# A change to a kernel

A Trainium2 kernel in Tile for eight cores. Each change is traced through the code before it is run; then its result is given, and at the end why.

## The inputs

From the reference program:

~~~python
kernel_name = 'mk_sandwich_d1_jaxref_r8_64f40e'
~~~

The reference program's inputs, by name, type and shape, before any split over the cores:

~~~text
L0_attn_x: bfloat16 [32, 256, 128]
L0_attn_Wq: bfloat16 [128, 128]
L0_attn_bq: bfloat16 [128]
L0_attn_Wk: bfloat16 [128, 128]
L0_attn_bk: bfloat16 [128]
L0_attn_Wv: bfloat16 [128, 128]
L0_attn_bv: bfloat16 [128]
L0_attn_Wo: bfloat16 [128, 128]
L0_attn_bo: bfloat16 [128]
L0_ffn_gamma_x: bfloat16 [128]
L0_ffn_gamma_slot: bfloat16 [128]
L0_ffn_slot_embeds: bfloat16 [8, 64, 128]
L0_ffn_w1: bfloat16 [128, 512]
L0_ffn_w2: bfloat16 [512, 128]
~~~

## The kernel

This version passes the check below.

~~~python
import numpy as np
import ml_dtypes
import concourse.bass as bass
from concourse import mybir
BF = mybir.dt.bfloat16
F32 = mybir.dt.float32
ACTF = mybir.ActivationFunctionType
ALU = mybir.AluOpType
AX = mybir.AxisListType
LN_EPS = 1e-5
RMS_EPS = 1e-12
LAG = 3
def input_shard_spec():
    return {"L0_attn_x": (("core_a", "core_b", "hbm"), None, None)}
def _consts():
    p = np.arange(128)
    c32, c4 = np.arange(32), np.arange(4)
    parts = {
        "ident": np.eye(128),
        "b128": (p[:, None] // 8 == p[None, :] // 8),
        "smask": ((p[:, None] // 8) % 4 == c32[None, :] // 8),
        "bi": (p[:, None] // 32 == c32[None, :] // 8),
        "cm": (p[:, None] % 32 <= c32[None, :]),
        "lt": (p[:, None] // 32 < c4[None, :]),
    }
    off, cols = {}, 0
    for k, v in parts.items():
        off[k] = (cols, v.shape[1])
        cols += v.shape[1]
    arr = np.concatenate([v.astype(np.float32) for v in parts.values()], axis=1).astype(ml_dtypes.bfloat16)
    fp = [((p[:, None] // 8) % 4 == c4[None, :]), (p[:, None] // 32 == c4[None, :])]
    return arr, off, np.concatenate([f.astype(np.float32) for f in fp], axis=1)
def bc(ap, n, axis=1):
    shp = list(ap.shape)
    shp.insert(axis, n)
    return ap.unsqueeze(axis).broadcast_to(shp)
def pipeline(gens, lag):
    gens = list(gens)
    tick, live = 0, [True] * len(gens)
    while any(live):
        for i, g in enumerate(gens):
            if live[i] and tick >= i * lag:
                try:
                    next(g)
                except StopIteration:
                    live[i] = False
        tick += 1
def kernel(tc, ins, outs):
    nc = tc.nc
    V, S, G, PE = nc.vector, nc.scalar, nc.gpsimd, nc.tensor
    x = ins["L0_attn_x"]
    out = outs[0]
    NB = 4
    T = 8
    carr, coff, farr = _consts()
    cd = nc.inline_tensor(carr, name="cbf")
    fd = nc.inline_tensor(farr, name="cf32")
    def mm(o, lhsT, rhs, start, stop, pos=None):
        PE.matmul(o, lhsT=lhsT, rhs=rhs, start=start, stop=stop, tile_position=pos, skip_group_check=True)
    with (
        tc.sbuf_pool(name="const", bufs=1) as cp,
        tc.sbuf_pool(name="work", bufs=3) as wp,
        tc.psum_pool(name="psum", bufs=8) as ps,
    ):
        def one(name, dt=F32, cols=512):
            return ps.tile([128, cols], dt, name=name, tag="bank")
        S.preload_act_table_set("natural_log_exp_and_others")
        x_sb = cp.tile([128, T, 128], BF, name="x_sb")
        xr = x.rearrange("b (p s) d -> p b (s d)", p=128)
        xs = x_sb[:].rearrange("p (b s) d -> p b (s d)", s=2)
        cb = cp.tile([128, carr.shape[1]], BF, name="cb")
        cf = cp.tile([128, farr.shape[1]], F32, name="cf")
        wqkvo = cp.tile([128, 4, 128], BF, name="wqkvo")
        colb = cp.tile([128, 8], BF, name="colb")
        rowb = cp.tile([1, 2, 128], BF, name="rowb")
        se = cp.tile([128, 4, 128], BF, name="se")
        w1 = cp.tile([128, 512], BF, name="w1")
        w2 = cp.tile([128, 4, 128], BF, name="w2")
        nc.sync.dma_start(out=xs[:, 0:2, :], in_=xr[:, 0:2, :])
        nc.sync.dma_start(out=cb[:], in_=cd[:, :])
        for i, w in enumerate(["Wq", "Wk", "Wv", "Wo"]):
            nc.sync.dma_start(out=wqkvo[:, i, :], in_=ins["L0_attn_" + w][:, :])
        nc.sync.dma_start(out=xs[:, 2:4, :], in_=xr[:, 2:4, :])
        for i, n in enumerate(["L0_attn_bq", "L0_attn_bk", "L0_attn_bv", "L0_ffn_gamma_x", "L0_ffn_gamma_slot"]):
            G.dma_start(out=colb[:, i : i + 1], in_=ins[n].rearrange("(p o) -> p o", o=1))
            if i == 1:
                G.dma_start(out=cf[:], in_=fd[:, :])
                G.dma_start(out=rowb[:, 0, :], in_=ins["L0_attn_bk"].rearrange("(o d) -> o d", o=1))
        G.dma_start(out=rowb[:, 1, :], in_=ins["L0_attn_bo"].rearrange("(o d) -> o d", o=1))
        nc.sync.dma_start(out=se[:], in_=ins["L0_ffn_slot_embeds"].rearrange("e t d -> (e t) d").rearrange("(k p) d -> p k d", p=128))
        nc.sync.dma_start(out=w1[:], in_=ins["L0_ffn_w1"][:, :])
        nc.sync.dma_start(out=w2[:], in_=ins["L0_ffn_w2"].rearrange("(k p) d -> p k d", p=128))
        def C(name):
            o, n = coff[name]
            return cb[:, o : o + n]
        ident, b128, smask, bi, cm, lt = (C(k) for k in ["ident", "b128", "smask", "bi", "cm", "lt"])
        hm4, gm4 = cf[:, 0:4], cf[:, 4:8]
        eps = cp.tile([128, 1], F32, name="eps")
        V.memset(eps[:], LN_EPS)
        ones = cp.tile([128, 128], BF, name="ones")
        V.memset(ones[:], 1.0)
        zrow = cp.tile([1, 512], BF, name="zrow")
        V.memset(zrow[:], 0.0)
        mhalf = cp.tile([128, 2], F32, name="mhalf")
        V.memset(mhalf[:], -0.5)
        def tl(shape, name, dt=BF):
            return cp.tile(shape, dt, name=name)
        xT = tl([128, 2, 512], "xT")
        QT = tl([128, 2, 512], "QT")
        KT = tl([128, 2, 512], "KT")
        Kexp = tl([128, 2, 16, 4, 32], "Kexp")
        Qg = tl([128, 2, 4, 512], "Qg")
        Kn = tl([128, T, 128], "Kn")
        Vn = tl([128, T, 128], "Vn")
        V2 = tl([128, 2, 16, 32], "V2")
        Vblk = tl([128, 2, 16, 4, 4, 8], "Vblk")
        Sc = tl([128, 2, 16, 32], "Sc")
        A = tl([128, 2, 4, 512], "A")
        QK = tl([128, 2, 512], "QK")
        attnT = tl([128, 2, 512], "attnT")
        x1 = tl([128, T, 128], "x1")
        xh = tl([128, T, 129], "xh")
        V.memset(xh[:, :, 128:129], 1.0)
        xhT = tl([128, 2, 512], "xhT")
        Dm = tl([128, NB, 2, 512], "Dm")
        CT = tl([128, NB, 4, 256], "CT")
        slT = tl([128, NB, 512], "slT")
        Pb = tl([128, NB, 4, 132], "Pb")
        V.memset(Pb[:, :, :, 128:132], 1.0)
        def rsq(dst, src, bias, scale=1.0):
            S.activation(dst, src, ACTF.Ln, bias=bias, scale=scale)
            S.activation(dst, dst, ACTF.Exp, scale=-0.5)
        WT = tl([128, 4, 128], "WT")
        WvP = tl([128, 4, 4, 8], "WvP")
        bq = tl([128, 2], "bq", F32)
        WoT = tl([128, 128], "WoT")
        brow = tl([1, 128], "brow")
        def attn_weights():
            pw = one("pw", BF, 1024)
            for i in range(3):
                PE.transpose(pw[:, i * 128 : (i + 1) * 128], wqkvo[:, i, :], ident)
            S.copy(WT[:, 0:3, :].rearrange("p a b -> p (a b)"), pw[:, 0:384])
            G.tensor_copy(bq[:], colb[:, 0:2])
            G.tensor_copy(WvP[:], WT[:, 2, :].rearrange("p (g h d) -> p h g d", g=4, h=4))
        def out_weights():
            pw = one("pw2", BF, 1024)
            PE.transpose(pw[:, 0:128], wqkvo[:, 3, :], ident)
            S.copy(WT[:, 3, :], pw[:, 0:128])
            wsum = tl([128, 1], "wsum", F32)
            V.reduce_sum(wsum[:], WT[:, 3, :], axis=AX.X)
            V.tensor_scalar(wsum[:], wsum[:], 1.0 / 128, None, op0=ALU.mult)
            V.tensor_scalar(WoT[:], WT[:, 3, :], wsum[:], None, op0=ALU.subtract)
            bsum = tl([1, 1], "bsum", F32)
            V.reduce_sum(bsum[:], rowb[:, 1, :], axis=AX.X)
            V.tensor_scalar(bsum[:], bsum[:], 1.0 / 128, None, op0=ALU.mult)
            boc = tl([1, 128], "boc", F32)
            V.tensor_scalar(boc[:], rowb[:, 1, :], bsum[:], None, op0=ALU.subtract)
            pbr = one("pbr")
            mm(pbr[0:1, 0:128], colb[:, 2:3], WoT[:], True, True)
            V.tensor_tensor(brow[:], pbr[0:1, 0:128], boc[:], op=ALU.add)
        w1g = tl([128, 512], "w1g")
        w2c = tl([128, 4, 128], "w2c")
        seT = tl([128, 512], "seT")
        def ffn_weights():
            gc = tl([128, 2], "gc", F32)
            G.tensor_copy(gc[:], colb[:, 3:5])
            gcol = tl([128, 1], "gcol", F32)
            G.tensor_scalar(gcol[:], gc[:, 0:1], gc[:, 1:2], float(np.sqrt(128.0)), op0=ALU.mult, op1=ALU.mult)
            ss = tl([128, 4], "ss", F32)
            junk = tl([128, 4, 128], "junk")
            for k in range(4):
                S.activation(junk[:, k, :], se[:, k, :], ACTF.Square, accum_out=ss[:, k : k + 1])
            V.tensor_scalar(ss[:], ss[:], RMS_EPS * RMS_EPS, None, op0=ALU.max)
            sr = tl([128, 4], "sr", F32)
            rsq(sr[:], ss[:], 0.0)
            sen = tl([128, 4, 128], "sen")
            for k in range(4):
                G.tensor_scalar(sen[:, k, :], se[:, k, :], sr[:, k : k + 1], 1.0, op0=ALU.mult, op1=ALU.mult)
            yield
            pt = one("pt", BF, 1024)
            for k in range(4):
                PE.transpose(pt[:, k * 128 : (k + 1) * 128], sen[:, k, :], ident)
            V.tensor_scalar(seT[:], pt[:, 0:512], gcol[:], None, op0=ALU.mult)
            yield
            G.tensor_scalar(w1g[:], w1[:], gc[:, 0:1], 1.0, op0=ALU.mult, op1=ALU.mult)
            w2s = tl([128, 4], "w2s", F32)
            V.reduce_sum(w2s[:], w2[:], axis=AX.X)
            V.tensor_scalar(w2s[:], w2s[:], -1.0 / 128, None, op0=ALU.mult)
            for k in range(4):
                G.tensor_scalar(w2c[:, k, :], w2[:, k, :], 1.0, w2s[:, k : k + 1], op0=ALU.mult, op1=ALU.add)
        def flat(ap):
            return ap.rearrange("p a b -> p (a b)")
        def attn(u):
            ts_ = range(4 * u, 4 * u + 4)
            st = wp.tile([128, 4, 6], F32, name="st")
            mv = wp.tile([128, 4, 2], F32, name="mv")
            for i, t in enumerate(ts_):
                V.bn_stats(st[:, i, :], x_sb[:, t, :])
            for i, t in enumerate(ts_):
                V.bn_aggr(mv[:, i, :], st[:, i, :])
            r1 = wp.tile([128, 4], F32, name="r1")
            rsq(r1[:], mv[:, :, 1], eps[:])
            nm = wp.tile([128, 4], F32, name="nm")
            G.tensor_scalar(nm[:], mv[:, :, 0], -1.0, 1.0, op0=ALU.mult, op1=ALU.mult)
            xn = wp.tile([128, 4, 128], BF, name="xn")
            for i, t in enumerate(ts_):
                V.tensor_scalar(xn[:, i, :], x_sb[:, t, :], mv[:, i, 0:1], r1[:, i : i + 1], op0=ALU.subtract, op1=ALU.mult)
            yield
            pt = one("pt", BF, 1024)
            for i in range(4):
                PE.transpose(pt[:, i * 128 : (i + 1) * 128], xn[:, i, :], ident)
            S.copy(xT[:, u, :].rearrange("p (b q s) -> p b s q", b=2, s=2), pt[:, 0:512].rearrange("p (b s q) -> p b s q", b=2, s=2))
            yield
            xb = xT[:, u, :]
            pk = one("pk")
            mm(pk[:], WT[:, 1, :], xb, True, True)
            S.activation(KT[:, u, :], pk[:], ACTF.Exp, bias=bq[:, 1:2])
            pq = one("pq")
            mm(pq[:], WT[:, 0, :], xb, True, True)
            S.activation(QT[:, u, :], pq[:], ACTF.Exp, bias=bq[:, 0:1])
            yield
            kt3 = KT[:, u, :].rearrange("p (c j) -> p c j", j=32)
            for h in range(4):
                V.tensor_scalar(Kexp[:, u, :, h, :], kt3, hm4[:, h : h + 1], None, op0=ALU.mult)
            for g in range(4):
                G.tensor_scalar(Qg[:, u, g, :], QT[:, u, :], gm4[:, g : g + 1], 1.0, op0=ALU.mult, op1=ALU.mult)
            pkn = one("pkn")
            mm(pkn[:], ones[0:1, :], bc(rowb[:, 0, :], 4), True, False)
            pvn = one("pvn")
            for i in range(4):
                xt = xb[:, i * 128 : (i + 1) * 128]
                mm(pkn[:, i * 128 : (i + 1) * 128], xt, WT[:, 1, :], False, True)
                mm(pvn[:, i * 128 : (i + 1) * 128], xt, WT[:, 2, :], True, True)
            S.activation(flat(Kn[:, 4 * u : 4 * u + 4, :]), pkn[:], ACTF.Exp)
            S.copy(flat(Vn[:, 4 * u : 4 * u + 4, :]), pvn[:])
            pv = one("pv")
            for c in range(16):
                for h in range(4):
                    mm(pv[32 * h : 32 * h + 32, c * 32 : (c + 1) * 32], xb[:, c * 32 : (c + 1) * 32], WvP[:, h, :, :], True, True, (0, 32 * h))
            S.copy(flat(V2[:, u, :, :]), pv[:])
            yield
            pas = [one("pa") for _ in range(4)]
            for c in range(16):
                for g in range(4):
                    mm(
                        pas[g][:, c * 32 : (c + 1) * 32],
                        Kexp[32 * g : 32 * g + 32, u, c, :, :].rearrange("p a b -> p (a b)"),
                        QT[32 * g : 32 * g + 32, u, c * 32 : (c + 1) * 32],
                        True, True, (32 * g, 0))
            for g in range(4):
                V.tensor_tensor(
                    A[:, u, g, :].rearrange("p (c i) -> p c i", i=32),
                    pas[g][:].rearrange("p (c i) -> p c i", i=32), bc(cm, 16), op=ALU.mult)
            yield
            v2 = V2[:, u, :, :].rearrange("p c (g d) -> p (c g) d", d=8)
            for h in range(4):
                V.tensor_scalar(Vblk[:, u, :, :, h, :].rearrange("p c g d -> p (c g) d"), v2, gm4[:, h : h + 1], None, op0=ALU.mult)
            pst = one("pst")
            mm(pst[:], zrow[:, 0:128], zrow[:], True, False)
            for i in (1, 3):
                for g in range(4):
                    gs = slice(32 * g, 32 * g + 32)
                    mm(pst[gs, i * 128 : (i + 1) * 128], Kn[:, 4 * u + i - 1, gs], bc(Vn[:, 4 * u + i - 1, gs], 4), False, False, (0, 32 * g))
            for c in (3, 2, 1):
                for i, t in enumerate(ts_):
                    for g in range(4):
                        gs = slice(32 * g, 32 * g + 32)
                        mm(pst[gs, i * 128 + c * 32 : i * 128 + (c + 1) * 32], Kn[0 : 32 * c, t, gs], Vn[0 : 32 * c, t, gs], False, True, (0, 32 * g))
            pk1 = one("pk1")
            for i, t in enumerate(ts_):
                odd = i % 2
                o = pk1[:, 4 * i : 4 * i + 4]
                if odd:
                    mm(o, Kn[:, t - 1, :], ones[:, 0:4], True, False)
                mm(o, Kn[:, t, :], lt, not odd, True)
            V.tensor_tensor(Sc[:, u, :, :], pst[:].rearrange("p (c k) -> p c k", k=32), bc(smask, 16), op=ALU.mult)
            V.tensor_tensor(
                QK[:, u, :].rearrange("p (c i) -> p c i", i=32),
                QT[:, u, :].rearrange("p (c i) -> p c i", i=32),
                bc(pk1[:, 0:16], 32, 2), op=ALU.mult)
            yield
            pd = one("pd")
            mm(pd[:], b128, QK[:, u, :], True, False)
            for g in range(4):
                mm(pd[32 * g : 32 * g + 32, :], bi, A[:, u, g, :], False, True, (0, 32 * g))
            rd = wp.tile([128, 512], F32, name="rd")
            S.activation(rd[:], pd[:], ACTF.Ln)
            S.activation(rd[:], rd[:], ACTF.Exp, scale=-1.0)
            yield
            pn = one("pn")
            mm(pn[:], zrow[:, 0:128], zrow[:], True, False)
            for c in range(16):
                for g in range(4):
                    o = pn[32 * g : 32 * g + 32, c * 32 : (c + 1) * 32]
                    if c % 8:
                        mm(o, Sc[:, u, c, :], Qg[:, u, g, c * 32 : (c + 1) * 32], False, False, (0, 32 * g))
                    mm(o, Vblk[:, u, c, g, :, :].rearrange("p h d -> p (h d)"), A[:, u, g, c * 32 : (c + 1) * 32], False, True, (0, 32 * g))
            V.tensor_tensor(
                attnT[:, u, :].rearrange("p (b s q) -> p b q s", b=2, s=2),
                pn[:].rearrange("p (b q s) -> p b q s", b=2, s=2),
                rd[:].rearrange("p (b q s) -> p b q s", b=2, s=2), op=ALU.mult)
            yield
            py = one("py")
            mm(py[:], ones[0:1, :], bc(brow[:], 4), True, False)
            for i in range(4):
                mm(py[:, i * 128 : (i + 1) * 128], attnT[:, u, i * 128 : (i + 1) * 128], WoT[:], False, True)
            vy = wp.tile([128, 4], F32, name="vy")
            jk = wp.tile([128, 4, 128], BF, name="jk")
            for i in range(4):
                S.activation(jk[:, i, :], py[:, i * 128 : (i + 1) * 128], ACTF.Square, accum_out=vy[:, i : i + 1])
            r2 = wp.tile([128, 4], F32, name="r2")
            rsq(r2[:], vy[:], eps[:], 1.0 / 128)
            yield
            v3 = wp.tile([128, 4], F32, name="v3")
            jk2 = wp.tile([128, 4, 128], BF, name="jk2")
            for i, t in enumerate(ts_):
                V.scalar_tensor_tensor(x1[:, t, :], py[:, i * 128 : (i + 1) * 128], r2[:, i : i + 1], x_sb[:, t, :], op0=ALU.mult, op1=ALU.add)
                S.activation(jk2[:, i, :], x1[:, t, :], ACTF.Square, bias=nm[:, i : i + 1], accum_out=v3[:, i : i + 1])
            fl = wp.tile([128, 4], F32, name="fl")
            V.tensor_scalar(fl[:], v3[:], 128 * LN_EPS, RMS_EPS * RMS_EPS / 128, op0=ALU.add, op1=ALU.mult)
            V.tensor_tensor(fl[:], fl[:], v3[:], op=ALU.max)
            r3 = wp.tile([128, 4], F32, name="r3")
            rsq(r3[:], fl[:], 0.0, 1.0 / 128)
            yield
            for i, t in enumerate(ts_):
                V.tensor_scalar(xh[:, t, 0:128], x1[:, t, :], mv[:, i, 0:1], r3[:, i : i + 1], op0=ALU.subtract, op1=ALU.mult)
            pt = one("pt", BF, 1024)
            for i, t in enumerate(ts_):
                PE.transpose(pt[:, i * 128 : (i + 1) * 128], xh[:, t, 0:128], ident)
            S.copy(xhT[:, u, :], pt[:, 0:512])
            yield
        exps = []
        def moe1(b):
            xt = xhT[:, b // 2, (b % 2) * 256 : (b % 2) * 256 + 256]
            plt = [one("plt") for _ in range(2)]
            pl = [one("pl") for _ in range(2)]
            mr = wp.tile([128, 2], BF, name="mr")
            mc = wp.tile([128, 4], BF, name="mc")
            for j in range(2):
                for k2 in range(2):
                    k = 2 * j + k2
                    mm(plt[j][:, k2 * 256 : (k2 + 1) * 256], seT[:, k * 128 : (k + 1) * 128], xt, k2 == 0, False)
                V.tensor_reduce(mc[:, 2 * j : 2 * j + 2], plt[j][:].rearrange("p (k n) -> p k n", k=2), axis=AX.X, op=ALU.max, negate=True)
            for s in range(2):
                mm(pl[s][:], xt[:, s * 128 : (s + 1) * 128], seT[:], True, False)
                V.tensor_reduce(mr[:, s : s + 1], pl[s][:], axis=AX.X, op=ALU.max, negate=True)
            yield
            for s in range(2):
                for k in range(4):
                    mm(pl[s][:, k * 128 : (k + 1) * 128], mc[:, k : k + 1].broadcast_to([128, 128]), ident, False, True)
                exps.append(S.activation(Dm[:, b, s, :], pl[s][:], ACTF.Exp))
            for j in range(2):
                for s in range(2):
                    mm(plt[j][:].rearrange("p (k s n) -> p k s n", k=2, s=2)[:, :, s, :], mr[:, s : s + 1].broadcast_to([128, 128]), bc(ident, 2), False, True)
                exps.append(S.activation(flat(CT[:, b, 2 * j : 2 * j + 2, :]), plt[j][:], ACTF.Exp))
            yield
            rs = wp.tile([128, 4], F32, name="rs")
            sl = wp.tile([128, 4, 128], BF, name="sl")
            for j in range(2):
                psl = one("psl")
                for k2 in range(2):
                    k = 2 * j + k2
                    for s in range(2):
                        mm(psl[:, k2 * 256 : k2 * 256 + 129], Dm[:, b, s, k * 128 : (k + 1) * 128], xh[:, 2 * b + s, :], s == 0, s == 1)
                p2 = psl[:].rearrange("p (k n) -> p k n", k=2)
                V.reciprocal(rs[:, 2 * j : 2 * j + 2], p2[:, :, 128])
                V.tensor_tensor(sl[:, 2 * j : 2 * j + 2, :], p2[:, :, 0:128], bc(rs[:, 2 * j : 2 * j + 2], 128, 2), op=ALU.mult)
            yield
            pt = one("pt", BF, 1024)
            for k in range(4):
                PE.transpose(pt[:, k * 128 : (k + 1) * 128], sl[:, k, :], ident)
            V.tensor_copy(slT[:, b, :], pt[:, 0:512])
            yield
        def moe2(b, oev):
            hT = wp.tile([128, 4, 512], BF, name="hT")
            for hc in range(4):
                ph = one("ph")
                mm(ph[:], w1g[:, hc * 128 : (hc + 1) * 128], slT[:, b, :], True, True)
                S.activation(hT[:, hc, :], ph[:], ACTF.Gelu)
            yield
            pp = one("pp")
            for k in range(4):
                for hc in range(4):
                    mm(pp[:, k * 128 : (k + 1) * 128], hT[:, hc, k * 128 : (k + 1) * 128], w2c[:, hc, :], hc == 0, hc == 3)
            V.tensor_copy(Pb[:, b, :, 0:128], pp[:].rearrange("p (k n) -> p k n", k=4))
            yield
            po = one("po")
            for s in range(2):
                for k in range(4):
                    mm(po[:, s * 256 : s * 256 + 129], CT[:, b, k, s * 128 : (s + 1) * 128], Pb[:, b, k, 0:129], k == 0, k == 3)
            st = wp.tile([128, 2, 6], F32, name="st4")
            mv = wp.tile([128, 2, 2], F32, name="mv4")
            s2 = wp.tile([128, 2], F32, name="s2")
            po2 = po[:].rearrange("p (s n) -> p s n", s=2)
            S.activation(s2[:], po2[:, :, 128], ACTF.Square, scale=float(np.sqrt(LN_EPS)))
            for s in range(2):
                V.bn_stats(st[:, s, :], po2[:, s, 0:128])
                V.bn_aggr(mv[:, s, :], st[:, s, :])
            q = wp.tile([128, 2], F32, name="q")
            V.tensor_tensor(q[:], mv[:, :, 1], s2[:], op=ALU.add)
            r = wp.tile([128, 2], F32, name="r4")
            G.tensor_tensor(r[:], q[:], mhalf[:], op=ALU.pow)
            for s in range(2):
                V.scalar_tensor_tensor(oev[:, s, :], po2[:, s, 0:128], r[:, s : s + 1], x1[:, 2 * b + s, :], op0=ALU.mult, op1=ALU.add)
            yield
        def merge(gens, starts):
            live, tick = [True] * len(gens), 0
            while any(live):
                for i, g in enumerate(gens):
                    if live[i] and tick >= starts[i]:
                        try:
                            next(g)
                        except StopIteration:
                            live[i] = False
                yield
                tick += 1
        def stream(u):
            if u == 0:
                attn_weights()
            yield from attn(u)
            yield from merge([moe1(2 * u), moe1(2 * u + 1)], [0, 1])
        def weights():
            out_weights()
            yield
            yield from ffn_weights()
        for _ in merge([stream(0), weights(), stream(1)], [0, 3, LAG]):
            pass
        mines = [cp.tile([128, 2, 128], BF, name=f"mine{b}") for b in range(NB)]
        evs = [cp.tile([128, 8, 256], BF, name=f"every{b}") for b in range(NB)]
        with tc.issue_after(exps[-1].ins):
            pipeline([moe2(b, mines[b]) for b in range(NB)], 1)
        with tc.collective(replica_groups=[list(range(8))], shared_outs=[e[:] for e in evs], sems=NB) as cc:
            for b in range(NB):
                cc.remote_dma_broadcast_einops(evs[b][:], mines[b][:].rearrange("p s d -> p (s d)"), remote_sem=cc.sems[b], repeat="R p f -> S p R f")
            for b in range(NB):
                cc.wait_inc(cc.sems[b], 16, acquire=[evs[b][:]])
        ov = out.rearrange("(r b) (p s) d -> b p r (s d)", b=NB, p=128)
        for b in range(NB):
            nc.sync.dma_start(out=ov[b], in_=evs[b][:])
~~~

## The check

Each version is built for the chip and then run in the instruction-level simulator with its race detector on. The run must end, and the outputs must be finite and agree with the reference within bounds. A version can fail by a data race, a semaphore race, a deadlock, NaN or inf, wrong values, a read of memory that it has not written, or a refusal by the build. The simulator fills memory that was never written with NaN and refuses most reads of bytes that still belong to an earlier tile. Tile gives a tile its slot at its first write; tiles of one tag take their slots in the order in which the code first writes them, while other ready work may be reordered; a deadlock over slots is found when the kernel is built.

## Change 1, to the kernel above

~~~diff
--- before.py
+++ after.py
@@ -112,8 +112,12 @@
         Qg = tl([128, 2, 4, 512], "Qg")
         Kn = tl([128, T, 128], "Kn")
         Vn = tl([128, T, 128], "Vn")
-        V2 = tl([128, 2, 16, 32], "V2")
-        Vblk = tl([128, 2, 16, 4, 4, 8], "Vblk")
+        Vblk = tl([128, 2, 16, 4, 32], "Vblk")
+        V.memset(Vblk[:, 0], 0.0)
+        G.memset(Vblk[:, 1], 0.0)
+        vd = [tc.dram_tile([128, 4, 128], BF, name=f"vd{u}") for u in range(2)]
+        xc = tl([128, T, 128], "xc")
+        x1c = tl([128, T, 128], "x1c")
         Sc = tl([128, 2, 16, 32], "Sc")
         A = tl([128, 2, 4, 512], "A")
         QK = tl([128, 2, 512], "QK")
@@ -139,9 +143,9 @@
             pw = one("pw", BF, 1024)
             for i in range(3):
                 PE.transpose(pw[:, i * 128 : (i + 1) * 128], wqkvo[:, i, :], ident)
-            S.copy(WT[:, 0:3, :].rearrange("p a b -> p (a b)"), pw[:, 0:384])
+            S.copy(WT[:, 0:2, :].rearrange("p a b -> p (a b)"), pw[:, 0:256])
+            S.copy(WvP[:], pw[:, 256:384].rearrange("p (g h d) -> p h g d", g=4, h=4))
             G.tensor_copy(bq[:], colb[:, 0:2])
-            G.tensor_copy(WvP[:], WT[:, 2, :].rearrange("p (g h d) -> p h g d", g=4, h=4))
         def out_weights():
             pw = one("pw2", BF, 1024)
             PE.transpose(pw[:, 0:128], wqkvo[:, 3, :], ident)
@@ -188,6 +192,8 @@
             V.tensor_scalar(w2s[:], w2s[:], -1.0 / 128, None, op0=ALU.mult)
             for k in range(4):
                 G.tensor_scalar(w2c[:, k, :], w2[:, k, :], 1.0, w2s[:, k : k + 1], op0=ALU.mult, op1=ALU.add)
+        def vg(t, g):
+            return Vn[:, t, :].rearrange("p (h g d) -> p h g d", h=4, g=4)[:, :, g, :]
         def flat(ap):
             return ap.rearrange("p a b -> p (a b)")
         def attn(u):
@@ -200,8 +206,6 @@
                 V.bn_aggr(mv[:, i, :], st[:, i, :])
             r1 = wp.tile([128, 4], F32, name="r1")
             rsq(r1[:], mv[:, :, 1], eps[:])
-            nm = wp.tile([128, 4], F32, name="nm")
-            G.tensor_scalar(nm[:], mv[:, :, 0], -1.0, 1.0, op0=ALU.mult, op1=ALU.mult)
             xn = wp.tile([128, 4, 128], BF, name="xn")
             for i, t in enumerate(ts_):
                 V.tensor_scalar(xn[:, i, :], x_sb[:, t, :], mv[:, i, 0:1], r1[:, i : i + 1], op0=ALU.subtract, op1=ALU.mult)
@@ -222,6 +226,8 @@
             kt3 = KT[:, u, :].rearrange("p (c j) -> p c j", j=32)
             for h in range(4):
                 V.tensor_scalar(Kexp[:, u, :, h, :], kt3, hm4[:, h : h + 1], None, op0=ALU.mult)
+            for i, t in enumerate(ts_):
+                G.tensor_scalar(xc[:, t, :], x_sb[:, t, :], mv[:, i, 0:1], 1.0, op0=ALU.subtract, op1=ALU.mult)
             for g in range(4):
                 G.tensor_scalar(Qg[:, u, g, :], QT[:, u, :], gm4[:, g : g + 1], 1.0, op0=ALU.mult, op1=ALU.mult)
             pkn = one("pkn")
@@ -230,14 +236,14 @@
             for i in range(4):
                 xt = xb[:, i * 128 : (i + 1) * 128]
                 mm(pkn[:, i * 128 : (i + 1) * 128], xt, WT[:, 1, :], False, True)
-                mm(pvn[:, i * 128 : (i + 1) * 128], xt, WT[:, 2, :], True, True)
+                mm(pvn[:, i * 128 : (i + 1) * 128], xt, WvP[:].rearrange("p h g d -> p (h g d)"), True, True)
             S.activation(flat(Kn[:, 4 * u : 4 * u + 4, :]), pkn[:], ACTF.Exp)
             S.copy(flat(Vn[:, 4 * u : 4 * u + 4, :]), pvn[:])
-            pv = one("pv")
-            for c in range(16):
-                for h in range(4):
-                    mm(pv[32 * h : 32 * h + 32, c * 32 : (c + 1) * 32], xb[:, c * 32 : (c + 1) * 32], WvP[:, h, :, :], True, True, (0, 32 * h))
-            S.copy(flat(V2[:, u, :, :]), pv[:])
+            nc.sync.dma_start(out=vd[u][:], in_=Vn[:, 4 * u : 4 * u + 4, :])
+            for h in range(4):
+                nc.sync.dma_start(
+                    out=Vblk[32 * h : 32 * h + 32, u, :, h, :].rearrange("p (t c) x -> p t c x", c=4),
+                    in_=vd[u][:].rearrange("(c j) t (h x) -> h j t c x", c=4, h=4)[h])
             yield
             pas = [one("pa") for _ in range(4)]
             for c in range(16):
@@ -252,20 +258,17 @@
                     A[:, u, g, :].rearrange("p (c i) -> p c i", i=32),
                     pas[g][:].rearrange("p (c i) -> p c i", i=32), bc(cm, 16), op=ALU.mult)
             yield
-            v2 = V2[:, u, :, :].rearrange("p c (g d) -> p (c g) d", d=8)
-            for h in range(4):
-                V.tensor_scalar(Vblk[:, u, :, :, h, :].rearrange("p c g d -> p (c g) d"), v2, gm4[:, h : h + 1], None, op0=ALU.mult)
             pst = one("pst")
             mm(pst[:], zrow[:, 0:128], zrow[:], True, False)
             for i in (1, 3):
                 for g in range(4):
                     gs = slice(32 * g, 32 * g + 32)
-                    mm(pst[gs, i * 128 : (i + 1) * 128], Kn[:, 4 * u + i - 1, gs], bc(Vn[:, 4 * u + i - 1, gs], 4), False, False, (0, 32 * g))
+                    mm(pst[gs, i * 128 : (i + 1) * 128], Kn[:, 4 * u + i - 1, gs], bc(vg(4 * u + i - 1, g), 4), False, False, (0, 32 * g))
             for c in (3, 2, 1):
                 for i, t in enumerate(ts_):
                     for g in range(4):
                         gs = slice(32 * g, 32 * g + 32)
-                        mm(pst[gs, i * 128 + c * 32 : i * 128 + (c + 1) * 32], Kn[0 : 32 * c, t, gs], Vn[0 : 32 * c, t, gs], False, True, (0, 32 * g))
+                        mm(pst[gs, i * 128 + c * 32 : i * 128 + (c + 1) * 32], Kn[0 : 32 * c, t, gs], vg(t, g)[0 : 32 * c], False, True, (0, 32 * g))
             pk1 = one("pk1")
             for i, t in enumerate(ts_):
                 odd = i % 2
@@ -294,7 +297,7 @@
                     o = pn[32 * g : 32 * g + 32, c * 32 : (c + 1) * 32]
                     if c % 8:
                         mm(o, Sc[:, u, c, :], Qg[:, u, g, c * 32 : (c + 1) * 32], False, False, (0, 32 * g))
-                    mm(o, Vblk[:, u, c, g, :, :].rearrange("p h d -> p (h d)"), A[:, u, g, c * 32 : (c + 1) * 32], False, True, (0, 32 * g))
+                    mm(o, Vblk[:, u, c, :, 8 * g : 8 * g + 8], A[:, u, g, c * 32 : (c + 1) * 32], False, True, (0, 32 * g))
             V.tensor_tensor(
                 attnT[:, u, :].rearrange("p (b s q) -> p b q s", b=2, s=2),
                 pn[:].rearrange("p (b q s) -> p b q s", b=2, s=2),
@@ -314,8 +317,8 @@
             v3 = wp.tile([128, 4], F32, name="v3")
             jk2 = wp.tile([128, 4, 128], BF, name="jk2")
             for i, t in enumerate(ts_):
-                V.scalar_tensor_tensor(x1[:, t, :], py[:, i * 128 : (i + 1) * 128], r2[:, i : i + 1], x_sb[:, t, :], op0=ALU.mult, op1=ALU.add)
-                S.activation(jk2[:, i, :], x1[:, t, :], ACTF.Square, bias=nm[:, i : i + 1], accum_out=v3[:, i : i + 1])
+                V.scalar_tensor_tensor(x1c[:, t, :], py[:, i * 128 : (i + 1) * 128], r2[:, i : i + 1], xc[:, t, :], op0=ALU.mult, op1=ALU.add)
+                S.activation(jk2[:, i, :], x1c[:, t, :], ACTF.Square, accum_out=v3[:, i : i + 1])
             fl = wp.tile([128, 4], F32, name="fl")
             V.tensor_scalar(fl[:], v3[:], 128 * LN_EPS, RMS_EPS * RMS_EPS / 128, op0=ALU.add, op1=ALU.mult)
             V.tensor_tensor(fl[:], fl[:], v3[:], op=ALU.max)
@@ -323,11 +326,13 @@
             rsq(r3[:], fl[:], 0.0, 1.0 / 128)
             yield
             for i, t in enumerate(ts_):
-                V.tensor_scalar(xh[:, t, 0:128], x1[:, t, :], mv[:, i, 0:1], r3[:, i : i + 1], op0=ALU.subtract, op1=ALU.mult)
+                V.tensor_scalar(xh[:, t, 0:128], x1c[:, t, :], r3[:, i : i + 1], None, op0=ALU.mult)
             pt = one("pt", BF, 1024)
             for i, t in enumerate(ts_):
                 PE.transpose(pt[:, i * 128 : (i + 1) * 128], xh[:, t, 0:128], ident)
             S.copy(xhT[:, u, :], pt[:, 0:512])
+            for i, t in enumerate(ts_):
+                G.tensor_scalar(x1[:, t, :], x1c[:, t, :], mv[:, i, 0:1], 1.0, op0=ALU.add, op1=ALU.mult)
             yield
         exps = []
         def moe1(b):
~~~

### Trace

1. Hunks in order.
 - Allocations: V2 goes. Vblk changes from [128,2,16,4,4,8] to [128,2,16,4,32] and is zeroed by two memsets. New are the DRAM tiles `vd[u]` [128,4,128] and the SBUF tiles `xc` and `x1c`.
 - attn_weights: WT slot 2 is no longer written. WvP comes from PSUM columns 256:384 of `pw` through ScalarE.
 - A new helper, `vg(t, g)`.
 - attn stage 1: `nm` goes.
 - attn stage 4: GpSimd writes `xc`. The Vn matmul uses WvP as its right operand. The `pv` bank (tag "bank") and its 64 matmuls go. Five DMAs on nc.sync go through `vd[u]` into Vblk.
 - attn stage 6: the four Vblk multiplies go, and the pst matmuls read `vg`.
 - pn: the stationary operand becomes `Vblk[:, u, c, :, 8 * g : 8 * g + 8]`.
 - Residual: x1c replaces x1 in the fused add, the Square and xh. GpSimd writes x1 later.

2. Removed names. V2 was written from `pv` and read only by the Vblk multiplies, and both are deleted. `nm` was read only by `bias=nm[:, i : i + 1]`, which is deleted. WT[:, 2, :] was read by the old WvP copy and the old pvn matmul, both replaced. The remaining WT reads are slots 0 and 1 (pq, pk, pkn) and slot 3 (out_weights). `S.copy(WT[:, 0:2, :]..., pw[:, 0:256])` writes slots 0 and 1. No name is left without a writer.

3. WvP. The source column of Wv is 32g + 8h + d. The copy reads `pw[:, 256:384].rearrange("p (g h d) -> p h g d", g=4, h=4)`, where 256:384 is the transposed Wv (i=2). The destination [128,4,4,8] is laid out (h,g,d). ScalarE reads bf16 from PSUM with a stride; the PSUM page of the Trainium skill allows that engine to read any dtype at a multiple of the element size, and the destination is SBUF. All 128 columns are written before the pvn matmul reads them.

4. Vn layout. `WvP[:].rearrange("p h g d -> p (h g d)")` is contiguous, 128 columns. Vn therefore holds column 32h + 8g + d. `vg(t, g)` takes "p (h g d)" and selects g, giving [128, 4(h), 8(d)] with steps 32 and 1. The old slice gs gave (h,d) for group g in the same order. For g=0, h=1, d=0, the old index 8 held head (0,1) and the new element 8 comes from column 32, which is (h=1,g=0). For g=3, h=3, d=7 both give the last element. The smask applied to pst keeps its meaning.

5. Are the pst operands legal? `bc(vg(4*u+i-1, g), 4)` inserts an axis of 4 with step 0: [128, 4, 4, 8], a partition dim and three free dims, 128 columns. The output is [32,128]. The skill's SBUF page describes a 4-D tensor layout in an operand; three free dims and one partition dim fit. The output is 2-D while the moving side has more dims, but the element counts agree at 128. `vg(t, g)[0 : 32 * c]` is [32c, 4, 8] for c=3,2,1, against a 32x32 output. Both operands start at partition 0, so the row position 0 in `(0, 32 * g)` holds.

6. The DRAM round trip. `nc.sync.dma_start(out=vd[u][:], in_=Vn[:, 4*u:4*u+4, :])` moves [128,4,128] into a tile of the same shape. The read is `"(c j) t (h x) -> h j t c x"` with [h], so it has shape [32 j, 4 t, 4 c, 32 x]. The destination is `Vblk[32h:32h+32, u, :, h, :]`, [32,16,32], split to [32,4,4,32]. For u=0, h=0: j=0, t=0, c=0 reads token partition 0 of tile 0 into chunk 0. A middle trip, t=2, c=1, j=5, reads partition 37 of tile 2 into chunk 9; its xb column is 2*128+37=293=9*32+5, which agrees. The last, t=3, c=3, j=31, reads partition 127 of tile 3 into chunk 15, j=31.

7. Does the DMA form stand? The partitions come from dim 0 on the SBUF side (32 rows from 32h); the later steps are 512, 128 and 1 elements inside a row. No later step crosses partitions, so the DMA page's warning about that is not met. The innermost run is 32 bf16, contiguous on both sides. Descriptors number 32*16=512 plus completions, well under 65,535 per engine. On the destination t and c can merge to 16; on the source j, t, c, x have steps 512, 128, 16384 and 1, where j and t can merge to 128 (512 = 128*4), while c and x stay apart. The DMA as written is four-dimensional, where the deepest DMA of the earlier code has three dims. The Trainium skill gives no lower limit on dims for a DMA, and whether the builder has one is not shown. This stays a risk without a deciding line.

8. Is the second DMA ordered after the first? The DMA page warns that one queue orders nothing between writes and later reads. `vd[u]` is created through `tc`, so its accesses are in the tile access history, and the reading DMA gets a wait on the completed write. Each u has its own tile, so there is no reuse across streams. `tc.dram_tile` itself is not printed elsewhere; a DRAM memory space exists for tiles. No raw access bypasses the tracking.

9. Vblk zeros. `V.memset(Vblk[:, 0], 0.0)` and `G.memset(Vblk[:, 1], 0.0)` cover both halves on all 128 partitions. Each DMA then overwrites partitions 32h..32h+31 at head index h. The off-diagonal blocks remain zero, as the old gm4 multiply left them (gm4 is p//32 == h). Tracked dependencies order the DMA after the memset (write-after-write), and the pn matmuls after the DMA (read-after-write). In pn the stationary slice is [128, 4, 8] with steps 32 and 1, 32 columns in (h,d) order, equal to the old flattened pair. The old code already gave a matmul a 3-D stationary operand, `WvP[:, h, :, :]`; the new one differs by its step, and TensorE's read takes element steps per dim.

10. Bank tag. Removing `pv` takes one first write out of the "bank" sequence. All other tiles keep their relative order and their releases. Can the DMA wait close a cycle? pn waits for Vblk, which waits for Vn, which is written from pvn; pvn is first written before pn and is released by the ScalarE copy. None of these needs a later bank. The sync queue holds the loads first, then these DMAs, whose waits are on earlier instructions. No cycle appears.

11. Residual. xc = x_sb - mean, by GpSimd on SBUF with one fp32 pointer scalar and an immediate. x1c = py*r2 + xc. Square(x1c) equals the old Square(x1 - mean), as nm was -mean. xh = x1c*r3. x1 = (x1c + mean)*1.0, written for every t in ts_ before moe2 reads `x1[:, 2 * b + s, :]`. `mv` has three slots and two users (u=0,1), so its later reads meet no reuse. xc is in bf16, so one or two extra bf16 roundings enter, of relative size about 2^-9. The old x1 was bf16 as well, and the centred values lose less in xh. This is small beside the other bf16 steps.

12. Space. Vblk keeps 2*16*4*32*2 = 8192 bytes per partition. V2 frees 2048; xc and x1c add 2048 each. Net growth is about 2 KiB, so no sum is needed.

13. Weighing. No value fault, unwritten read or unordered access was found. The riskiest new access is the four-dim DMA from `vd[u]` into Vblk; its indices close through `"(c j) t (h x) -> h j t c x"` and its order through the tracked DRAM tile. What remains open is a builder limit on DMA dims, which would be a refusal, and more faintly the tolerance for the added rounding. The forecast is a pass.

Verdict before the run: it passes the check (chance of passing: 70 in 100).

### Result

The version was refused by the build.

~~~text
AssertionError: matmul: the stationary operand (lhsT) lowers to [[4096, 128], [32, 4], [1, 8]], which must be a [K, M] pattern with exactly one free dimension (got 3 dims including the partition dim); slice or rearrange lhsT so its free dims merge (the compiler back end: "RHS AP can only have one free dimension")
~~~

## Trying a fix

The message's [[4096, 128], [32, 4], [1, 8]] is `Vblk[:, u, c, :, 8 * g : 8 * g + 8]`: a row holds 2*16*4*32 = 4096 elements, h steps 32 four times, d steps 1 eight times. Merging needs a step of 8 for h, since d covers 8; it is 32. Trace step 9 likened this to the contiguous `WvP[:, h, :, :]`, whose dims do merge. The changed pn line set it off. A repair needs 32 columns in (h,d) order at one step. Ordering `WvP`, hence `Vn` and `Vblk`, as (h,d,g) puts them at 4*(8h+d)+g, step 4. Each head still owns 32 contiguous columns, so the DMAs and zeros stand; a (g,h,d) `Vblk` would cut their runs to 8 elements. `vg` must follow. No other printed stationary operand has unmergeable free dims.

~~~diff
--- before.py
+++ after.py
@@ -136,5 +136,5 @@
             S.activation(dst, dst, ACTF.Exp, scale=-0.5)
         WT = tl([128, 4, 128], "WT")
-        WvP = tl([128, 4, 4, 8], "WvP")
+        WvP = tl([128, 4, 8, 4], "WvP")
         bq = tl([128, 2], "bq", F32)
         WoT = tl([128, 128], "WoT")
@@ -145,5 +145,5 @@
                 PE.transpose(pw[:, i * 128 : (i + 1) * 128], wqkvo[:, i, :], ident)
             S.copy(WT[:, 0:2, :].rearrange("p a b -> p (a b)"), pw[:, 0:256])
-            S.copy(WvP[:], pw[:, 256:384].rearrange("p (g h d) -> p h g d", g=4, h=4))
+            S.copy(WvP[:], pw[:, 256:384].rearrange("p (g h d) -> p h d g", g=4, h=4))
             G.tensor_copy(bq[:], colb[:, 0:2])
         def out_weights():
@@ -194,5 +194,5 @@
                 G.tensor_scalar(w2c[:, k, :], w2[:, k, :], 1.0, w2s[:, k : k + 1], op0=ALU.mult, op1=ALU.add)
         def vg(t, g):
-            return Vn[:, t, :].rearrange("p (h g d) -> p h g d", h=4, g=4)[:, :, g, :]
+            return Vn[:, t, :].rearrange("p (k g) -> p k g", g=4)[:, :, g]
         def flat(ap):
             return ap.rearrange("p a b -> p (a b)")
@@ -237,5 +237,5 @@
                 xt = xb[:, i * 128 : (i + 1) * 128]
                 mm(pkn[:, i * 128 : (i + 1) * 128], xt, WT[:, 1, :], False, True)
-                mm(pvn[:, i * 128 : (i + 1) * 128], xt, WvP[:].rearrange("p h g d -> p (h g d)"), True, True)
+                mm(pvn[:, i * 128 : (i + 1) * 128], xt, WvP[:].rearrange("p h d g -> p (h d g)"), True, True)
             S.activation(flat(Kn[:, 4 * u : 4 * u + 4, :]), pkn[:], ACTF.Exp)
             S.copy(flat(Vn[:, 4 * u : 4 * u + 4, :]), pvn[:])
@@ -298,5 +298,5 @@
                     if c % 8:
                         mm(o, Sc[:, u, c, :], Qg[:, u, g, c * 32 : (c + 1) * 32], False, False, (0, 32 * g))
-                    mm(o, Vblk[:, u, c, :, 8 * g : 8 * g + 8], A[:, u, g, c * 32 : (c + 1) * 32], False, True, (0, 32 * g))
+                    mm(o, flat(Vblk[:, u, c, :, :]).rearrange("p (k g) -> p k g", g=4)[:, :, g], A[:, u, g, c * 32 : (c + 1) * 32], False, True, (0, 32 * g))
             V.tensor_tensor(
                 attnT[:, u, :].rearrange("p (b s q) -> p b q s", b=2, s=2),
~~~

The stationary operand becomes 128 partitions by one free dim of 32 elements at step 4, offset g, which meets the message's rule. `vg` gives the same 32 columns, so the sums and `smask` keep their meaning, and the moving side loses a dim. No space or bank count changes. What is left is a fault that this refusal hid, most likely in the four-dim DMAs out of `vd[u]` or in the rounding of `xc`. Chance of passing: 80 in 100.

The patched version passed the check.

The run confirms that the build takes the step-4 operand, that the DMAs through `vd[u]` build as written, and that the outputs stay within bounds; the patched version was not run on a chip. The patch cures the fault for the check and gives up no part of the change. The five edits passed together, and no run tested one alone. The printed code shows no other place to mend.

## Why change 1 failed

The rule comes from the message: a matmul's lhsT must lower to a [K, M] pattern with exactly one free dimension. Before the change, `Vblk[:, u, c, g, :, :].rearrange("p h d -> p (h d)")` met it, because a group's (h,d) block lay contiguous, with steps 8 and 1 that merge into one run of 32.

On a chip. The build refuses this version, so no program exists and nothing reaches a chip.

The trace in hindsight. Step 9 went wrong. It wrote the steps out, "[128, 4, 8] with steps 32 and 1", and then accepted them because "The old code already gave a matmul a 3-D stationary operand, `WvP[:, h, :, :]`; the new one differs by its step". That precedent is false: in the old `pv` matmul lhsT is `xb[:, c * 32 : (c + 1) * 32]`, and `WvP[:, h, :, :]` is rhs, the moving operand, so it shows nothing about the stationary side. The step is no detail either, since it decides whether the dims merge. The closing phrase, that TensorE's read takes element steps per dim, holds, but it does not say how many free dims the build accepts in lhsT.

Before the run, the printed code showed that every stationary operand of the passing kernel reduces to one free dim, while this one cannot; the exact limit is known from the message.

Step 13 ranked the four-dim DMA as the riskiest access. The patched version leaves that DMA as it was and passed, so the build accepted it.

To carry over. When a layout change turns a matmul's lhsT into a strided slice, write its [step, count] pairs and check that the free dims merge into one: among the free dims of count above 1, each outer step must equal the inner step times the inner count.
